# A change to a kernel

A Trainium2 kernel in Tile for eight cores. Each change is traced through the code before it is run; then its result is given, and at the end why.

## The inputs

From the reference program:

~~~python
kernel_name = 'mk_seq_postln_d2_jaxref_r4_bee1ac'
~~~

The reference program's inputs, by name, type and shape, before any split over the cores:

~~~text
L0_attn_x: bfloat16 [4, 1024, 512]
L0_attn_wq: bfloat16 [512, 512]
L0_attn_wk: bfloat16 [512, 512]
L0_attn_wv: bfloat16 [512, 512]
L0_attn_wo: bfloat16 [512, 512]
L0_attn_bo: bfloat16 [512]
L0_ffn_W1: bfloat16 [2048, 512]
L0_ffn_b1: bfloat16 [2048]
L0_ffn_W2: bfloat16 [512, 2048]
L0_ffn_b2: bfloat16 [512]
L1_attn_Wq: bfloat16 [512, 512]
L1_attn_bq: bfloat16 [512]
L1_attn_Wk: bfloat16 [512, 512]
L1_attn_bk: bfloat16 [512]
L1_attn_Wv: bfloat16 [512, 512]
L1_attn_bv: bfloat16 [512]
L1_attn_Wo: bfloat16 [512, 512]
L1_attn_bo: bfloat16 [512]
L1_ffn_W0: bfloat16 [2048, 512]
L1_ffn_bias0: bfloat16 [2048]
L1_ffn_W1: bfloat16 [512, 2048]
L1_ffn_bias1: bfloat16 [512]
~~~

## The kernel

This version passes the check below.

~~~python
import math
import numpy as np
from concourse import mybir, bass
from concourse.libnrt import get_dma_mask_from_physical, PhysicalAddress, logical_to_physical_core_id
F32 = mybir.dt.float32
BF = mybir.dt.bfloat16
FP16 = mybir.dt.float16
ALU = mybir.AluOpType
AF = mybir.ActivationFunctionType
AX = mybir.AxisListType
GROUPS = [list(range(8))]
ALL8 = ("core_a", "core_b", "hbm")
def input_shard_spec():
    return {
        "L0_attn_x": (("core_a", "core_b"), None, None),
        "L0_attn_wq": (None, "hbm"),
        "L0_attn_wk": (None, "hbm"),
        "L0_attn_wv": (None, "hbm"),
        "L0_ffn_W1": (ALL8, None),
        "L0_ffn_W2": (None, ALL8),
        "L1_attn_Wq": (ALL8, None),
        "L1_attn_Wk": (ALL8, None),
        "L1_attn_Wv": (ALL8, None),
        "L1_attn_Wo": (ALL8, None),
        "L1_ffn_W0": (ALL8, None),
        "L1_ffn_W1": (None, ALL8),
    }
class Peers:
    def __init__(self, tc):
        self.tc = tc
    def arms(self):
        return self.tc.SwitchCoreId([mybir.EngineType.Pool], n=128)
    @staticmethod
    def target(arm, rank):
        d = logical_to_physical_core_id(
            arm.logical - arm.logical % 8 + rank, arm.node_id_4, trn_type="TRN2")
        mask = get_dma_mask_from_physical(int(arm) % 128, d)
        return PhysicalAddress.from_phys(d), mask
    @staticmethod
    def incoming(arm, ranks):
        n = 0
        base = arm.logical - arm.logical % 8
        for r in ranks:
            s = logical_to_physical_core_id(base + r, arm.node_id_4, trn_type="TRN2")
            d = logical_to_physical_core_id(arm.logical, arm.node_id_4, trn_type="TRN2")
            n += bin(get_dma_mask_from_physical(s, d)).count("1")
        return n
def kernel(tc, ins, outs):
    nc = tc.nc
    out = outs[0]
    pid = nc.partition_id()
    half = pid % 2
    PE, ACT, DVE, POOL, SP = nc.tensor, nc.scalar, nc.vector, nc.gpsimd, nc.sync
    SCALE = 1.0 / math.sqrt(32.0)
    MAGIC = 12582912.0
    peers = Peers(tc)
    decay = np.exp(-np.arange(1024, dtype=np.float64) / 1024.0)
    dk = decay.reshape(2, 2, 2, 128).transpose(1, 3, 0, 2).reshape(2, 128, 4)
    dec_dram = nc.inline_tensor(
        np.ascontiguousarray(np.concatenate([dk, 1e-6 / dk], axis=2).astype(np.float32)), name="decay_tab")
    eye = np.eye(128, dtype=np.float32)
    bf = mybir.dt.np(BF)
    eyeb_dram = nc.inline_tensor(eye.astype(bf), name="eyeb_tab")
    cm = np.where(np.arange(128)[:, None] <= np.arange(128)[None, :], 3.0e38, 0.0)
    cm_dram = nc.inline_tensor(cm.astype(bf), name="cmask_tab")
    bm = np.zeros((128, 132), dtype=np.float32)
    for j in range(4):
        bm[j * 32:(j + 1) * 32, j * 32:(j + 1) * 32] = 1.0
        bm[j * 32:(j + 1) * 32, 128 + j] = 1.0
    f32_dram = nc.inline_tensor(np.ascontiguousarray(np.concatenate([eye, bm, bm], axis=1)), name="f32_tab")
    with tc.sbuf_pool(name="const", bufs=1) as cst, \
         tc.sbuf_pool(name="wts", bufs=1) as wp, \
         tc.manual_schedule(engines={mybir.EngineType.PE, mybir.EngineType.Activation, mybir.EngineType.DVE}):
        at_cm = tc.sbuf_pool(name="attn", bufs=1)
        at = at_cm.__enter__()
        pool = {}
        ps_cm = tc.psum_pool(name="ps1", bufs=1)
        pool["p"] = ps_cm.__enter__()
        bufs = {"s": 3, "a": 1, "m": 1}
        def psS(shape, dt, name):
            return pool["p"].tile(shape, dt, tag="s", bufs=bufs["s"], name=name)
        def psA(shape, dt, name):
            return pool["p"].tile(shape, dt, tag="a", bufs=bufs["a"], name=name)
        def psM(shape, dt, name):
            return pool["p"].tile(shape, dt, tag="m", bufs=bufs["m"], name=name)
        xin = at.tile([128, 8, 512], BF, name="xin")
        xd = ins["L0_attn_x"]
        def load_x(eng, t0, n):
            eng.dma_start(out=xin[:, t0:t0 + n, :],
                          in_=xd[0, t0 * 128:(t0 + n) * 128, :].rearrange("(t p) d -> p t d", p=128))
        wq = at.tile([128, 4, 256], BF, name="wq")
        wk = at.tile([128, 4, 256], BF, name="wk")
        wv = at.tile([128, 4, 256], BF, name="wv")
        w1n = at.tile([128, 2, 512], BF, name="w1n")
        w2n = at.tile([128, 4, 256], BF, name="w2n")
        qkn = wp.tile([128, 512], BF, name="qkn")
        von = wp.tile([128, 512], BF, name="von")
        f0n = wp.tile([128, 2, 512], BF, name="f0n")
        f1n = wp.tile([128, 4, 256], BF, name="f1n")
        identb = cst.tile([128, 128], BF, name="identb")
        cmask = cst.tile([128, 128], BF, name="cmask")
        f32t = cst.tile([128, 392], F32, name="f32t")
        identf = f32t[:, 0:128]
        bmask = f32t[:, 128:392].rearrange("p (a b) -> p a b", a=2)
        def load_c(eng, tl, nm):
            eng.dma_start(out=tl[:], in_=ins[nm][:, :].rearrange("(c p) d -> p c d", p=128))
        load_x(SP, 0, 2)
        ACT.dma_start(out=identb[:], in_=eyeb_dram[:, :])
        load_c(ACT, wk, "L0_attn_wk")
        load_c(SP, wq, "L0_attn_wq")
        load_c(ACT, w1n, "L0_ffn_W1")
        load_x(SP, 2, 2)
        load_c(ACT, w2n, "L0_ffn_W2")
        load_c(SP, wv, "L0_attn_wv")
        SP.dma_start(out=cmask[:], in_=cm_dram[:, :])
        SP.dma_start(out=f32t[:], in_=f32_dram[:, :])
        load_x(SP, 4, 2)
        load_x(SP, 6, 2)
        SP.dma_start(out=qkn[0:64, :], in_=ins["L1_attn_Wq"][:, :])
        SP.dma_start(out=qkn[64:128, :], in_=ins["L1_attn_Wk"][:, :])
        SP.dma_start(out=von[0:64, :], in_=ins["L1_attn_Wv"][:, :])
        SP.dma_start(out=von[64:128, :], in_=ins["L1_attn_Wo"][:, :])
        load_c(SP, f0n, "L1_ffn_W0")
        load_c(SP, f1n, "L1_ffn_W1")
        bst = cst.tile([36, 128], BF, name="bstage")
        SP.dma_start(out=bst[0:16, :], in_=ins["L0_ffn_b1"][:].rearrange("(c p) -> c p", p=128))
        SP.dma_start(out=bst[16:32, :], in_=ins["L1_ffn_bias0"][:].rearrange("(c p) -> c p", p=128))
        SP.dma_start(out=bst[32:36, :], in_=ins["L1_attn_bq"][:].rearrange("(c p) -> c p", p=128))
        wo = wp.tile([128, 4, 512], BF, name="wo")
        wod = ins["L0_attn_wo"]
        SP.dma_start(out=wo[:, 0:2, :], in_=wod[bass.ds(half * 256, 256), :].rearrange("(c p) d -> p c d", p=128))
        SP.dma_start(out=wo[:, 2:4, :], in_=wod[bass.ds(256 - half * 256, 256), :].rearrange("(c p) d -> p c d", p=128))
        xown = wp.tile([128, 4, 512], BF, name="xown")
        for q in range(2):
            SP.dma_start(out=xown[:, 2 * q:2 * q + 2, :],
                         in_=xd[0, bass.ds(half * 256 + q * 512, 256), :].rearrange("(t p) d -> p t d", p=128))
        brow = cst.tile([1, 5, 512], BF, name="brow")
        for i, nm in enumerate(("L0_attn_bo", "L1_attn_bk", "L1_attn_bv", "L1_attn_bo", "L1_ffn_bias1")):
            SP.dma_start(out=brow[:, i, :], in_=ins[nm][None, :])
        b2bc = cst.tile([128, 512], BF, name="b2bc")
        SP.dma_start(out=b2bc[:], in_=ins["L0_ffn_b2"][:].partition_broadcast(128))
        dtab = cst.tile([128, 8], F32, name="dtab")
        SP.dma_start(out=dtab[:], in_=dec_dram[bass.ds(half, 1), :, :].rearrange("o p c -> (o p) c"))
        ACT.preload_act_table_set("natural_log_exp_and_others")
        ones = cst.tile([128, 512], BF, name="ones")
        DVE.memset(ones[:], 1.0)
        zeros = cst.tile([1, 32], BF, name="zeros")
        DVE.memset(zeros[:], 0.0)
        onesf = cst.tile([128, 128], F32, name="onesf")
        DVE.memset(onesf[:], 1.0)
        epsc = cst.tile([128, 3], F32, name="epsc")
        DVE.memset(epsc[:, 0:1], 1e-5)
        DVE.memset(epsc[:, 1:2], MAGIC)
        DVE.memset(epsc[:, 2:3], -0.5)
        def warm(n):
            pw = psA([128, 512], F32, "warm")
            for _ in range(n):
                PE.matmul(pw[:], lhsT=ones[:, 0:128], rhs=ones[:], start=True, stop=True)
        warm(7)
        xT = at.tile([128, 4, 1024], BF, name="xT")
        KQ = at.tile([128, 2, 2, 1024], BF, name="KQ")
        V = at.tile([128, 8, 256], BF, name="V")
        def make_xT(ch, eng):
            pt = psM([128, 4, 2, 128], BF, "xtp")
            for t in range(2):
                for c in range(4):
                    PE.transpose(pt[:, c, t, :], xin[:, 2 * ch + t, c * 128:(c + 1) * 128], identb[:])
            eng(xT[:, :, ch * 256:(ch + 1) * 256], pt[:].rearrange("p c t w -> p c (t w)"))
        def proj_KQ(g, ch, eng):
            ps = psM([128, 2, 256], F32, "projT")
            for k, w in ((0, wk), (1, wq)):
                for c in range(4):
                    PE.matmul(ps[:, k, :], lhsT=w[:, c, g * 128:(g + 1) * 128],
                              rhs=xT[:, c, ch * 256:(ch + 1) * 256], start=(c == 0), stop=(c == 3))
            eng(KQ[:, g, :, ch * 256:(ch + 1) * 256], ps[:])
        def proj_V(ch, eng):
            ps = psM([128, 2, 256], F32, "projV")
            for t in range(2):
                for c in range(4):
                    PE.matmul(ps[:, t, :], lhsT=xT[:, c, (2 * ch + t) * 128:(2 * ch + t + 1) * 128],
                              rhs=wv[:, c, :], start=(c == 0), stop=(c == 3))
            eng(V[:, 2 * ch:2 * ch + 2, :], ps[:])
        def gather(dst, src, stream):
            with tc.collective(replica_groups=GROUPS, stream=stream, shared_outs=[dst[:]], sems=1) as cc:
                inc = cc.remote_dma_broadcast_einops(dst[:], src[:], remote_sem=cc.sems[0], repeat="R p f -> S p R f")
                cc.wait_inc(cc.sems[0], inc, acquire=[dst[:]])
        am = cst.tile([128, 2], F32, name="am")
        amx = cst.tile([1, 2], F32, name="amx")
        amg = cst.tile([1, 8, 2], F32, name="amg")
        dl = cst.tile([1, 4], F32, name="dl")
        dlb = cst.tile([128, 4], F32, name="dlb")
        sh1 = wp.tile([128, 2048], BF, name="sh1")
        sh2 = wp.tile([128, 1024], BF, name="sh2")
        sh3 = wp.tile([128, 2048], BF, name="sh3")
        WF = wp.tile([128, 8, 2048], BF, name="WF")
        WA = wp.tile([128, 8, 1024], BF, name="WA")
        WG = wp.tile([128, 8, 2048], BF, name="WG")
        T = [at.tile([128, 1024], BF, name="T%d" % i) for i in range(2)]
        wflat = [w1n[:].rearrange("p a b -> p (a b)"), w2n[:].rearrange("p a b -> p (a b)")]
        cp = cst.tile([128, 4], F32, name="cp")
        cnts = cst.tile([1, 4], F32, name="cnts")
        cng = cst.tile([1, 8, 4], F32, name="cng")
        al = cst.tile([1, 4], F32, name="al")
        aln = cst.tile([1, 2, 2], F32, name="aln")
        alb = cst.tile([128, 4], F32, name="alb")
        bcolf = cst.tile([128, 36], F32, name="bcolf")
        def absmax(i):
            DVE.tensor_reduce(am[:, i:i + 1], wflat[i], axis=AX.X, op=ALU.max, apply_absolute_value=True)
        def absmax_send():
            pam = psM([1, 2, 128], F32, "pam")
            for i in range(2):
                PE.transpose(pam[:, i, :], am[:, i:i + 1], identf)
            DVE.tensor_reduce(amx[:], pam[:], axis=AX.X, op=ALU.max)
            gather(amg, amx, "amax")
        def thresholds():
            DVE.tensor_reduce(dl[:, 0:2], amg[:].rearrange("p r k -> p k r"), axis=AX.X, op=ALU.max)
            DVE.tensor_scalar(dl[:, 2:4], dl[:, 0:2], -0.05, None, op0=ALU.mult)
            DVE.tensor_scalar(dl[:, 0:2], dl[:, 0:2], 0.05, None, op0=ALU.mult)
            pdl = psM([128, 4], F32, "pdl")
            PE.matmul(pdl[:], lhsT=onesf[0:1, :], rhs=dl[:], start=True, stop=True)
            DVE.tensor_copy(dlb[:], pdl[:])
        def ternarize(i):
            A = at.tile([128, 1024], BF, name="mA")
            B = at.tile([128, 1024], BF, name="mB")
            DVE.tensor_scalar(A[:], wflat[i], dlb[:, i:i + 1], None, op0=ALU.is_gt)
            DVE.tensor_scalar(B[:], wflat[i], dlb[:, 2 + i:3 + i], None, op0=ALU.is_lt)
            DVE.tensor_tensor(T[i][:], A[:], B[:], op=ALU.subtract)
        def trans_block(dst_aps, src_aps, eng=None):
            pt = psM([128, len(src_aps), 128], BF, "wtp")
            for j, s in enumerate(src_aps):
                PE.transpose(pt[:, j, :], s, identb[:])
            (eng or DVE.tensor_copy)(dst_aps, pt[:])
        def wf1():
            trans_block(sh1[:, 0:1024].rearrange("p (c k) -> p c k", c=8),
                        [T[0][:, h * 512 + c * 128:h * 512 + (c + 1) * 128] for c in range(4) for h in range(2)])
        def wf2():
            trans_block(sh1[:, 1024:2048].rearrange("p (h k) -> p h k", h=8),
                        [T[1][:, o * 256 + h * 128:o * 256 + (h + 1) * 128] for h in range(2) for o in range(4)])
            gather(WF, sh1, "wf")
        s2 = sh2[:].rearrange("p (c m) -> p c m", c=4)
        def wa1():
            trans_block(s2[:, :, 0:128], [qkn[:, c * 128:(c + 1) * 128] for c in range(4)])
        def wa2():
            trans_block(s2[:, :, 128:256], [von[:, c * 128:(c + 1) * 128] for c in range(4)])
            gather(WA, sh2, "wa")
        def wg():
            trans_block(sh3[:, 0:1024].rearrange("p (c k) -> p c k", c=8),
                        [f0n[:, h, c * 128:(c + 1) * 128] for c in range(4) for h in range(2)], ACT.copy)
            trans_block(sh3[:, 1024:2048].rearrange("p (c k) -> p c k", c=8),
                        [f1n[:, o, h * 128:(h + 1) * 128] for h in range(2) for o in range(4)], ACT.copy)
            gather(WG, sh3, "wg")
        def count(i):
            P = at.tile([128, 1024], BF, name="mP")
            DVE.tensor_tensor_reduce(P[:], T[i][:], wflat[i], 1.0, 0.0, ALU.mult, ALU.add, cp[:, 2 * i:2 * i + 1])
            DVE.tensor_tensor_reduce(P[:], T[i][:], T[i][:], 1.0, 0.0, ALU.mult, ALU.add, cp[:, 2 * i + 1:2 * i + 2])
        def count_send():
            pc = psM([1, 4], F32, "pcnt")
            PE.matmul(pc[:], lhsT=onesf[:, 0:1], rhs=cp[:], start=True, stop=True)
            DVE.tensor_copy(cnts[:], pc[:])
            gather(cng, cnts, "cnt")
        def alphas():
            DVE.tensor_reduce(al[:], cng[:].rearrange("p r k -> p k r"), axis=AX.X, op=ALU.add)
            alv = al[:].rearrange("p (i k) -> p i k", k=2)
            DVE.tensor_scalar(aln[:, :, 1:2], alv[:, :, 1:2], 1.0, None, op0=ALU.max)
            DVE.reciprocal(aln[:, :, 1:2], aln[:, :, 1:2])
            DVE.tensor_tensor(aln[:, :, 0:1], alv[:, :, 0:1], aln[:, :, 1:2], op=ALU.mult)
            pal = psM([128, 4], F32, "pal")
            PE.matmul(pal[:], lhsT=onesf[0:1, :], rhs=aln[:].rearrange("p i k -> p (i k)"), start=True, stop=True)
            DVE.tensor_copy(alb[:], pal[:])
            pbc = psM([128, 36], BF, "pbc")
            PE.transpose(pbc[:], bst[:], identb[0:36, 0:36])
            DVE.tensor_copy(bcolf[:], pbc[:])
        x1 = wp.tile([128, 4, 512], FP16, name="x1")
        x1T = wp.tile([128, 4, 512], FP16, name="x1T")
        lnp = wp
        lnst = {}
        def ln_bn(src, k):
            st6 = lnp.tile([128, 6], F32, name="bst6", bufs=4)
            DVE.bn_stats(st6[:], src)
            mv = lnp.tile([128, 2], F32, name="bmv", bufs=4)
            DVE.bn_aggr(mv[:], st6[:])
            lnst[k] = [mv, lnp.tile([128, 1], F32, name="brs", bufs=4)]
        def ln_rs(k, how):
            mv, rs = lnst[k]
            if how == "lnexp":
                ACT.activation(rs[:], mv[:, 1:2], AF.Ln, bias=epsc[:, 0:1])
                ACT.activation(rs[:], rs[:], AF.Exp, scale=-0.5)
            elif how == "rsqrt":
                ACT.activation(rs[:], mv[:, 1:2], AF.Abs_reciprocal_sqrt, bias=epsc[:, 0:1])
            else:
                POOL.tensor_scalar(rs[:], mv[:, 1:2], 1e-5, None, op0=ALU.add)
                POOL.tensor_tensor(rs[:], rs[:], epsc[:, 2:3], op=ALU.pow)
        def ln_ap(dst, src, k):
            mv, rs = lnst[k]
            DVE.tensor_scalar(dst, src, mv[:, 0:1], rs[:], op0=ALU.subtract, op1=ALU.mult)
        def ln_all(dst, src, k, how):
            ln_bn(src, k)
            ln_rs(k, how)
            ln_ap(dst, src, k)
        def transp(dst, src, ident, dt, t, eng):
            pt = psM([128, 4, 128], dt, "trp")
            for c in range(4):
                PE.transpose(pt[:, c, :], src[:, c * 128:(c + 1) * 128], ident[:])
            eng(dst[:, :, t * 128:(t + 1) * 128], pt[:])
        identh = cst.tile([128, 128], FP16, name="identh")
        ctx = at.tile([128, 4, 2, 256], BF, name="ctx")
        cx = wp.tile([128, 2, 4, 256], BF, name="cx")
        def exchange_ctx(qh):
            with tc.collective(replica_groups=GROUPS, stream="ctx%d" % qh, shared_outs=[cx[:, qh, 2:4, :]], sems=1) as cc:
                for arm in peers.arms():
                    me = arm.logical % 8
                    pa, mask = peers.target(arm, me ^ 1)
                    cc.remote_dma(cx[:, qh, 2:4, :], ctx[:, 2 * qh + 1 - me % 2, :, :], remote_sem=cc.sems[0],
                                  pid=pa.pnc, routing_id=pa.rid, dma_engine_mask=mask)
                    cc.wait_inc(cc.sems[0], peers.incoming(arm, [me ^ 1]), acquire=[cx[:, qh, 2:4, :]])
            DVE.tensor_copy(cx[:, qh, 0:2, :].rearrange("p g w -> p (g w)"),
                            ctx[:, bass.ds(half + 2 * qh, 1), :, :].rearrange("p o g w -> p (o g w)"))
        wops = {}
        def wo_mm(t):
            q, w = t // 2, t % 2
            ps = wops[t] = psM([128, 512], F32, "wops")
            PE.matmul(ps[:], lhsT=ones[0:1, 0:128], rhs=brow[:, 0, :], start=True, stop=False)
            PE.matmul(ps[:], lhsT=identb[:], rhs=xown[:, t, :], start=False, stop=False)
            for c in range(4):
                PE.matmul(ps[:], lhsT=cx[:, q, c, w * 128:(w + 1) * 128], rhs=wo[:, c, :], start=False, stop=(c == 3))
        def wo_out(t):
            z = at.tile([128, 512], F32, name="zS", bufs=2)
            DVE.tensor_copy(z[:], wops[t][:])
            wops[t] = z
            ln_bn(z[:], t)
        steps = [(g, qc, kp) for g in range(2) for qc in range(4) for kp in range(qc + 1)]
        Pt = {}
        def scores(i):
            g, qc, kp = steps[i]
            diag = kp == qc
            wid = 384 if diag else 512
            for hp in range(2):
                st = psS([128, 2, 512], F32, "st")
                for k in range(2):
                    off = 128 if diag and k else 0
                    for hh in range(2):
                        r = (hp * 2 + hh) * 32
                        PE.matmul(st[:, hh, k * 256:k * 256 + 256 - off],
                                  lhsT=KQ[r:r + 32, g, 0, (2 * kp + k) * 128:(2 * kp + k + 1) * 128],
                                  rhs=KQ[r:r + 32, g, 1, qc * 256 + off:(qc + 1) * 256],
                                  start=True, stop=True, tile_position=(r, 0))
                P = at.tile([128, 2, 512], BF, name="P", bufs=6)
                ACT.activation(P[:, :, 0:wid], st[:, :, 0:wid], AF.Exp, scale=SCALE)
                Pt[i, hp] = P
        def causal(i):
            g, qc, kp = steps[i]
            if kp == qc:
                for hp in range(2):
                    Pv = Pt[i, hp][:].rearrange("p h (k w) -> p h k w", k=2)[:, :, :, 0:128]
                    DVE.tensor_tensor(Pv, Pv, cmask[:, None, None, :].to_broadcast([128, 2, 2, 128]), op=ALU.min)
        cur = {}
        def values(i):
            g, qc, kp = steps[i]
            diag = kp == qc
            if kp == 0:
                cur["acc"] = psA([128, 2, 256], F32, "acc")
                for h in range(4):
                    PE.matmul(cur["acc"][h * 32:(h + 1) * 32].rearrange("p a b -> p (a b)"), lhsT=zeros[0:1, :],
                              rhs=ones[0:1, :], start=True, stop=False, tile_position=(0, h * 32))
            acc = cur["acc"]
            for w in range(2):
                for k in range(2):
                    off = 128 if diag and k else 0
                    for h in range(4):
                        PE.matmul(acc[h * 32:(h + 1) * 32, w, off:256],
                                  lhsT=ones[:, 0:32] if w else V[:, 2 * kp + k, g * 128 + h * 32:g * 128 + (h + 1) * 32],
                                  rhs=Pt[i, h // 2][:, h % 2, k * 256:k * 256 + 256 - off],
                                  start=False, stop=(diag and k == 1 and w == 1), tile_position=(0, h * 32))
            if not diag:
                return None
            src = acc
            if i + 1 < len(steps):
                src = at.tile([128, 2, 256], F32, name="accS", bufs=2)
                DVE.tensor_copy(src[:], acc[:])
            rec = at.tile([128, 256], F32, name="rec", bufs=2)
            ACT.activation(rec[:], src[:, 1, :], AF.Ln)
            ACT.activation(rec[:], rec[:], AF.Exp, scale=-1.0)
            def finish():
                DVE.tensor_tensor(ctx[:, qc, g, :], src[:, 0, :], rec[:], op=ALU.mult)
            return finish
        dcopy, acopy = DVE.tensor_copy, ACT.copy
        def warmM(n):
            pw = psM([128, 512], F32, "warmM")
            for _ in range(n):
                PE.matmul(pw[:], lhsT=ones[:, 0:128], rhs=ones[:], start=True, stop=True)
        pre = {
            0: [lambda: proj_V(0, dcopy), lambda: make_xT(1, acopy), lambda: proj_KQ(0, 1, dcopy)],
            2: [lambda: make_xT(2, dcopy), lambda: proj_KQ(0, 2, dcopy)],
            5: [lambda: proj_KQ(0, 3, dcopy)],
        }
        fill = {
            0: [lambda: absmax(0)],
            1: [lambda: proj_V(1, dcopy), lambda: absmax(1)],
            2: [absmax_send],
            3: [lambda: proj_V(2, dcopy)],
            4: [lambda: make_xT(3, dcopy), thresholds],
            5: [lambda: ternarize(0)],
            6: [lambda: proj_V(3, dcopy), lambda: ternarize(1)],
            7: [wf1, lambda: warmM(1)],
            8: [wf2, lambda: warmM(1)],
            90: [lambda: proj_KQ(1, 0, dcopy)],
            9: [lambda: proj_KQ(1, 1, dcopy)], 10: [lambda: count(0)],
            11: [lambda: proj_KQ(1, 2, dcopy), lambda: count(1)], 12: [count_send],
            13: [lambda: dcopy(identh[:], identb[:]), lambda: warmM(1)],
            14: [lambda: exchange_ctx(0), lambda: proj_KQ(1, 3, dcopy)],
            15: [wa1, lambda: warmM(1)],
            16: [wa2, lambda: warmM(1)],
            17: [lambda: wo_mm(0), lambda: wo_out(0)],
            18: [lambda: ln_rs(0, "lnexp"), lambda: wo_mm(1), lambda: wo_out(1), lambda: ln_ap(x1[:, 0, :], wops[0][:], 0)],
            19: [lambda: ln_rs(1, "lnexp"), lambda: transp(x1T, x1[:, 0, :], identh, FP16, 0, dcopy),
                 lambda: ln_ap(x1[:, 1, :], wops[1][:], 1)],
        }
        pre[9] = fill.pop(90)
        make_xT(0, acopy)
        proj_KQ(0, 0, acopy)
        scores(0)
        causal(0)
        fin_ = None
        for i in range(len(steps)):
            last = i + 1 == len(steps)
            for f in pre.get(i, ()):
                f()
            if not last:
                scores(i + 1)
            for f in fill.get(i, ()):
                f()
            if fin_:
                fin_()
            fin_ = values(i)
            if not last:
                causal(i + 1)
        fin_()
        exchange_ctx(1)
        transp(x1T, x1[:, 1, :], identh, FP16, 1, dcopy)
        alphas()
        at_cm.__exit__(None, None, None)
        ps_cm.__exit__(None, None, None)
        ps_cm = tc.psum_pool(name="ps2", bufs=1, reuse_waits="tile")
        pool["p"] = ps_cm.__enter__()
        bufs.update({"s": 2, "a": 2, "m": 2})
        lt_cm = tc.sbuf_pool(name="late", bufs=1, reuse_waits="tile")
        wk_ = lt_cm.__enter__()
        def xr(name, dt):
            return wk_.tile([128, 4, 512], dt, name=name)
        def xt(name, dt):
            return wk_.tile([128, 4, 512], dt, name=name, tag="xt", bufs=2)
        WF1 = WF[:, :, 0:1024].rearrange("p r (c h) -> p r c h", c=4)
        WF2 = WF[:, :, 1024:2048].rearrange("p r (h o) -> p r h o", h=2)
        hT = wk_.tile([128, 16, 512], FP16, name="hT")
        def ffn1(xTt, W1v, bias0, scale, hf, r2):
            ps = psS([128, 4, 256], F32, "f1ps")
            for k in range(4):
                for c in range(4):
                    PE.matmul(ps[:, k, :], lhsT=W1v[:, r2 * 2 + k // 2, c, (k % 2) * 128:(k % 2 + 1) * 128],
                              rhs=xTt[:, c, hf * 256:(hf + 1) * 256], start=(c == 0), stop=(c == 3))
            for k in range(4):
                i = r2 * 4 + k
                ACT.activation(hT[:, i, hf * 256:(hf + 1) * 256], ps[:, k, :], AF.Gelu,
                               bias=bcolf[:, bias0 + i:bias0 + i + 1], scale=scale)
        ACT.preload_act_table(AF.Gelu)
        a1 = alb[:, 0:1]
        ffn1(x1T, WF1, 0, a1, 0, 0)
        wo_mm(2)
        ffn1(x1T, WF1, 0, a1, 0, 1)
        wo_mm(3)
        ln_all(x1[:, 2, :], wops[2][:], 2, "pool")
        ffn1(x1T, WF1, 0, a1, 0, 2)
        ln_all(x1[:, 3, :], wops[3][:], 3, "pool")
        transp(x1T, x1[:, 2, :], identh, FP16, 2, dcopy)
        ffn1(x1T, WF1, 0, a1, 0, 3)
        transp(x1T, x1[:, 3, :], identh, FP16, 3, dcopy)
        for r2 in range(4):
            ffn1(x1T, WF1, 0, a1, 1, r2)
        ACT.preload_act_table(AF.Abs_reciprocal_sqrt)
        y = wk_.tile([128, 4, 512], F32, name="y")
        ym = cst.tile([128, 4], F32, name="ym")
        for t in range(4):
            ps = psA([128, 512], F32, "f2ps")
            for i in range(16):
                PE.matmul(ps[:], lhsT=hT[:, i, t * 128:(t + 1) * 128], rhs=WF2[:, i // 2, i % 2, :],
                          start=(i == 0), stop=(i == 15))
            DVE.scalar_tensor_tensor(y[:, t, :], ps[:], alb[:, 2:3], b2bc[:], op0=ALU.mult, op1=ALU.add)
            DVE.tensor_reduce(ym[:, t:t + 1], y[:, t, :], axis=AX.X, op=ALU.max, apply_absolute_value=True)
        ym1 = cst.tile([128, 1], F32, name="ym1")
        DVE.tensor_reduce(ym1[:], ym[:], axis=AX.X, op=ALU.max)
        pym = psM([1, 128], F32, "pym")
        warm(2)
        PE.transpose(pym[:], ym1[:], identf)
        yx = cst.tile([1, 1], F32, name="yx")
        DVE.tensor_reduce(yx[:], pym[:], axis=AX.X, op=ALU.max)
        yg = cst.tile([1, 8, 1], F32, name="yg")
        gather(yg, yx, "ymax")
        wg()
        zps = {}
        def z_x1(t):
            zps[t] = psA([128, 512], F32, "zps")
            PE.matmul(zps[t][:], lhsT=identh[:], rhs=x1[:, t, :], start=True, stop=False)
        def warmS(n):
            pw = psS([128, 512], F32, "warmS")
            for _ in range(n):
                PE.matmul(pw[:], lhsT=ones[:, 0:128], rhs=ones[:], start=True, stop=True)
        z_x1(0)
        z_x1(1)
        warmS(4)
        pys = psM([128, 8], F32, "pys")
        PE.matmul(pys[:], lhsT=onesf[0:1, :], rhs=yg[:].rearrange("p r k -> p (r k)"), start=True, stop=True)
        warmS(4)
        ysb = cst.tile([128, 4], F32, name="ysb")
        DVE.tensor_reduce(ysb[:, 0:1], pys[:], axis=AX.X, op=ALU.max)
        DVE.tensor_scalar(ysb[:, 0:1], ysb[:, 0:1], 1.0 / 7.0, 1e-8, op0=ALU.mult, op1=ALU.add)
        DVE.reciprocal(ysb[:, 1:2], ysb[:, 0:1])
        dhi = cst.tile([128, 128], BF, name="dhi")
        DVE.tensor_scalar(dhi[:], identf, ysb[:, 0:1], None, op0=ALU.mult)
        hib = cst.tile([128, 1], BF, name="hib")
        DVE.tensor_copy(hib[:], ysb[:, 0:1])
        DVE.tensor_tensor(ysb[:, 2:3], ysb[:, 0:1], hib[:], op=ALU.subtract)
        dlo = cst.tile([128, 128], BF, name="dlo")
        DVE.tensor_scalar(dlo[:], identf, ysb[:, 2:3], None, op0=ALU.mult)
        x2, x2T = xr("x2", BF), xt("x2T", BF)
        WAv = WA[:].rearrange("p r (c m) -> p r c m", c=4)
        Kr = wk_.tile([128, 4, 512], BF, name="Kr")
        Vr = wk_.tile([128, 4, 4, 132], BF, name="Vr")
        POOL.memset(Vr[:, :, :, 128:132], 1.0)
        qts = {}
        def q_act(t):
            yt = y[:, t, :]
            ACT.activation(yt, yt, AF.Identity, bias=epsc[:, 1:2], scale=ysb[:, 1:2])
        def q_dve(t):
            qt = qts[t] = wk_.tile([128, 512], BF, name="qt", bufs=4)
            DVE.tensor_scalar(qt[:], y[:, t, :], MAGIC, 7.0, op0=ALU.subtract, op1=ALU.min)
            DVE.tensor_scalar(qt[:], qt[:], -7.0, None, op0=ALU.max)
        def z_q(t):
            PE.matmul(zps[t][:], lhsT=dhi[:], rhs=qts[t][:], start=False, stop=False)
            PE.matmul(zps[t][:], lhsT=dlo[:], rhs=qts[t][:], start=False, stop=True)
        kvps = {}
        def kv(t, k):
            if k == 0:
                kvps[t] = psS([128, 2, 512], F32, "kvps")
            ps = kvps[t]
            b0, m0 = ((1, 64), (2, 128))[k]
            PE.matmul(ps[:, k, :], lhsT=ones[0:1, 0:128], rhs=brow[:, b0, :], start=True, stop=False)
            for c in range(4):
                PE.matmul(ps[:, k, :], lhsT=x2T[:, c, t * 128:(t + 1) * 128],
                          rhs=WAv[:, :, c, m0:m0 + 64], start=False, stop=(c == 3))
        def k_out(t):
            ACT.activation(Kr[:, t, :], kvps[t][:, 0, :], AF.Relu, scale=dtab[:, t:t + 1])
        def v_out(t):
            DVE.tensor_copy(Vr[:, t, :, 0:128], kvps[t][:, 1, :].rearrange("p (m k) -> p m k", m=4))
        def x2_T(t):
            transp(x2T, x2[:, t, :], identb, BF, t, acopy)
        def bn(t):
            ln_bn(zps[t][:], t)
            ln_rs(t, "rsqrt")
        def ap(t):
            ln_ap(x2[:, t, :], zps[t][:], t)
        for t in range(4):
            q_act(t)
        q_dve(0)
        z_q(0)
        q_dve(1)
        z_q(1)
        bn(0)
        q_dve(2)
        ap(0)
        warmS(3)
        x2_T(0)
        z_x1(2)
        z_q(2)
        bn(1)
        q_dve(3)
        ap(1)
        kv(0, 0)
        x2_T(1)
        z_x1(3)
        z_q(3)
        k_out(0)
        bn(2)
        ap(2)
        kv(0, 1)
        kv(1, 0)
        x2_T(2)
        k_out(1)
        v_out(0)
        bn(3)
        ap(3)
        kv(1, 1)
        kv(2, 0)
        x2_T(3)
        k_out(2)
        v_out(1)
        kv(2, 1)
        kv(3, 0)
        k_out(3)
        v_out(2)
        kv(3, 1)
        v_out(3)
        QTl = wk_.tile([128, 4, 512], BF, name="QTl")
        def q_proj(m):
            ps = psM([128, 512], F32, "qps")
            for c in range(4):
                for k in range(2):
                    PE.matmul(ps[k * 64:(k + 1) * 64, :], lhsT=WAv[:, 2 * m + k, c, 0:64], rhs=x2T[:, c, :],
                              start=(c == 0), stop=(c == 3), tile_position=(0, k * 64))
            ACT.activation(QTl[:, m, :], ps[:], AF.Relu, bias=bcolf[:, 32 + m:33 + m])
        q_proj(0)
        kvp = wk_.tile([128, 4, 132], F32, name="kvp")
        for mp in range(2):
            pk = psA([128, 2, 132], F32, "pk")
            for mm in range(2):
                m = mp * 2 + mm
                for t in range(4):
                    PE.matmul(pk[:, mm, :], lhsT=Kr[:, t, m * 128:(m + 1) * 128], rhs=Vr[:, t, m, :],
                              start=(t == 0), stop=(t == 3))
            DVE.tensor_tensor(kvp[:, mp * 2:mp * 2 + 2, :], pk[:], bmask, op=ALU.mult)
        kvr = wk_.tile([128, 4, 132], F32, name="kvr")
        with tc.collective(replica_groups=GROUPS, stream="kv", shared_outs=[kvr[:]], sems=1) as cc:
            for arm in peers.arms():
                me = arm.logical % 8
                pa, mask = peers.target(arm, me ^ 1)
                cc.remote_dma(kvr[:], kvp[:], remote_sem=cc.sems[0],
                              pid=pa.pnc, routing_id=pa.rid, dma_engine_mask=mask)
                cc.wait_inc(cc.sems[0], peers.incoming(arm, [me ^ 1]), acquire=[kvr[:]])
        for m in range(1, 4):
            q_proj(m)
        warmS(2)
        kvb = wk_.tile([128, 4, 132], BF, name="kvb")
        DVE.tensor_tensor(kvb[:], kvp[:], kvr[:], op=ALU.add)
        aoT = xt("aoT", BF)
        x3, x3T = xr("x3", FP16), xt("x3T", FP16)
        aos = []
        for tp in range(2):
            ps = psS([128, 2, 512], F32, "nps")
            pd = psA([128, 2, 16], F32, "dps")
            for tt in range(2):
                t = tp * 2 + tt
                for m in range(4):
                    lq = QTl[:, m, t * 128:(t + 1) * 128]
                    PE.matmul(ps[:, tt, m * 128:(m + 1) * 128], lhsT=lq, rhs=kvb[:, m, 0:128], start=True, stop=True)
                    PE.matmul(pd[:, tt, m * 4:(m + 1) * 4], lhsT=lq, rhs=kvb[:, m, 128:132], start=True, stop=True)
            rd = wk_.tile([128, 2, 16, 1], F32, name="rd", bufs=2)
            DVE.tensor_tensor(rd[:, :, :, 0], pd[:], dtab[:, 4 + 2 * tp:6 + 2 * tp, None].to_broadcast([128, 2, 16]),
                              op=ALU.add)
            DVE.reciprocal(rd[:, :, :, 0], rd[:, :, :, 0])
            for tt in range(2):
                ao = wk_.tile([128, 16, 32], BF, name="ao", bufs=4)
                DVE.tensor_tensor(ao[:], ps[:, tt, :].rearrange("p (h k) -> p h k", k=32),
                                  rd[:, tt].to_broadcast([128, 16, 32]), op=ALU.mult)
                aos.append(ao)
        pos = {}
        def ao_T(t):
            transp(aoT, aos[t][:].rearrange("p h k -> p (h k)"), identb, BF, t, acopy)
        def lwo(t):
            po = pos[t] = psA([128, 512], F32, "lwo")
            PE.matmul(po[:], lhsT=ones[0:1, 0:128], rhs=brow[:, 3, :], start=True, stop=False)
            PE.matmul(po[:], lhsT=identb[:], rhs=x2[:, t, :], start=False, stop=False)
            for c in range(4):
                PE.matmul(po[:], lhsT=aoT[:, c, t * 128:(t + 1) * 128], rhs=WAv[:, :, c, 192:256], start=False, stop=(c == 3))
        def bn3(t, how):
            ln_bn(pos[t][:], t)
            ln_rs(t, how)
        def ap3(t):
            ln_ap(x3[:, t, :], pos[t][:], t)
        WG1 = WG[:, :, 0:1024].rearrange("p r (c h) -> p r c h", c=4)
        WG2 = WG[:, :, 1024:2048].rearrange("p r (h o) -> p r h o", h=2)
        warmS(2)
        ao_T(0)
        ao_T(1)
        lwo(0)
        ao_T(2)
        lwo(1)
        ao_T(3)
        bn3(0, "rsqrt")
        bn3(1, "rsqrt")
        ap3(0)
        lwo(2)
        ap3(1)
        transp(x3T, x3[:, 0, :], identh, FP16, 0, acopy)
        bn3(2, "pool")
        lwo(3)
        transp(x3T, x3[:, 1, :], identh, FP16, 1, acopy)
        bn3(3, "pool")
        ap3(2)
        ap3(3)
        ACT.preload_act_table(AF.Gelu)
        ffn1(x3T, WG1, 16, 1.0, 0, 0)
        transp(x3T, x3[:, 2, :], identh, FP16, 2, dcopy)
        ffn1(x3T, WG1, 16, 1.0, 0, 1)
        transp(x3T, x3[:, 3, :], identh, FP16, 3, dcopy)
        ffn1(x3T, WG1, 16, 1.0, 0, 2)
        ffn1(x3T, WG1, 16, 1.0, 0, 3)
        for r2 in range(4):
            ffn1(x3T, WG1, 16, 1.0, 1, r2)
        ACT.preload_act_table(AF.Abs_reciprocal_sqrt)
        x4 = xr("x4", BF)
        fw = WF[:].rearrange("p (t a) d -> p t (a d)", t=4)
        for t in range(4):
            ps = psA([128, 512], F32, "g2ps")
            PE.matmul(ps[:], lhsT=ones[0:1, 0:128], rhs=brow[:, 4, :], start=True, stop=False)
            PE.matmul(ps[:], lhsT=identh[:], rhs=x3[:, t, :], start=False, stop=False)
            for i in range(16):
                PE.matmul(ps[:], lhsT=hT[:, i, t * 128:(t + 1) * 128], rhs=WG2[:, i // 2, i % 2, :],
                          start=False, stop=(i == 15))
            ln_all(x4[:, t, :], ps[:], t, "rsqrt")
            ft = fw[:, t, :].rearrange("p (r d) -> p r d", r=8)
            r0 = (t // 2) * 512 + (t % 2) * 128
            with tc.collective(replica_groups=GROUPS, stream="out%d" % t, shared_outs=[fw[:, t, :]], sems=1) as cc:
                for arm in tc.SwitchCoreId([mybir.EngineType.Pool, mybir.EngineType.SP], n=128):
                    me = arm.logical % 8
                    if me:
                        pa, mask = peers.target(arm, 0)
                        cc.remote_dma(ft[:, me, :], x4[:, t, :], remote_sem=cc.sems[0],
                                      pid=pa.pnc, routing_id=pa.rid, dma_engine_mask=mask)
                    else:
                        SP.dma_start(out=out[0, r0:r0 + 128, :], in_=x4[:, t, :])
                        cc.wait_entry_barrier(synchronizes=[fw[:, t, :]])
                        cc.wait_inc(cc.sems[0], peers.incoming(arm, range(1, 8)), acquire=[fw[:, t, :]])
                        SP.dma_start(out=out[1:4, r0:r0 + 128, :].rearrange("b w d -> w b d"), in_=ft[:, 2:8:2, :])
                        SP.dma_start(out=out[0:4, r0 + 256:r0 + 384, :].rearrange("b w d -> w b d"), in_=ft[:, 1:8:2, :])
        lt_cm.__exit__(None, None, None)
        ps_cm.__exit__(None, None, None)
~~~

## The check

Each version is built for the chip and then run in the instruction-level simulator with its race detector on. The run must end, and the outputs must be finite and agree with the reference within bounds. A version can fail by a data race, a semaphore race, a deadlock, NaN or inf, wrong values, a read of memory that it has not written, or a refusal by the build. The simulator fills memory that was never written with NaN and refuses most reads of bytes that still belong to an earlier tile. Tile gives a tile its slot at its first write; tiles of one tag take their slots in the order in which the code first writes them, while other ready work may be reordered; a deadlock over slots is found when the kernel is built.

## Change 1, to the kernel above

~~~diff
--- before.py
+++ after.py
@@ -76,7 +76,7 @@
         pool = {}
         ps_cm = tc.psum_pool(name="ps1", bufs=1)
         pool["p"] = ps_cm.__enter__()
-        bufs = {"s": 3, "a": 1, "m": 1}
+        bufs = {"s": 2, "a": 2, "m": 2}
         def psS(shape, dt, name):
             return pool["p"].tile(shape, dt, tag="s", bufs=bufs["s"], name=name)
         def psA(shape, dt, name):
@@ -166,20 +166,25 @@
                 for c in range(4):
                     PE.transpose(pt[:, c, t, :], xin[:, 2 * ch + t, c * 128:(c + 1) * 128], identb[:])
             eng(xT[:, :, ch * 256:(ch + 1) * 256], pt[:].rearrange("p c t w -> p c (t w)"))
-        def proj_KQ(g, ch, eng):
-            ps = psM([128, 2, 256], F32, "projT")
-            for k, w in ((0, wk), (1, wq)):
-                for c in range(4):
-                    PE.matmul(ps[:, k, :], lhsT=w[:, c, g * 128:(g + 1) * 128],
-                              rhs=xT[:, c, ch * 256:(ch + 1) * 256], start=(c == 0), stop=(c == 3))
-            eng(KQ[:, g, :, ch * 256:(ch + 1) * 256], ps[:])
-        def proj_V(ch, eng):
-            ps = psM([128, 2, 256], F32, "projV")
-            for t in range(2):
-                for c in range(4):
-                    PE.matmul(ps[:, t, :], lhsT=xT[:, c, (2 * ch + t) * 128:(2 * ch + t + 1) * 128],
-                              rhs=wv[:, c, :], start=(c == 0), stop=(c == 3))
-            eng(V[:, 2 * ch:2 * ch + 2, :], ps[:])
+        part = {}
+        def proj_KQ(g, ch, k, eng=None):
+            if k == 0:
+                part["kq"] = psM([128, 2, 256], F32, "projT")
+            ps = part["kq"]
+            for c in range(4):
+                PE.matmul(ps[:, k, :], lhsT=(wk, wq)[k][:, c, g * 128:(g + 1) * 128],
+                          rhs=xT[:, c, ch * 256:(ch + 1) * 256], start=(c == 0), stop=(c == 3))
+            if k:
+                (eng or DVE.tensor_copy)(KQ[:, g, :, ch * 256:(ch + 1) * 256], ps[:])
+        def proj_V(ch, t, eng=None):
+            if t == 0:
+                part["v"] = psM([128, 2, 256], F32, "projV")
+            ps = part["v"]
+            for c in range(4):
+                PE.matmul(ps[:, t, :], lhsT=xT[:, c, (2 * ch + t) * 128:(2 * ch + t + 1) * 128],
+                          rhs=wv[:, c, :], start=(c == 0), stop=(c == 3))
+            if t:
+                (eng or DVE.tensor_copy)(V[:, 2 * ch:2 * ch + 2, :], ps[:])
         def gather(dst, src, stream):
             with tc.collective(replica_groups=GROUPS, stream=stream, shared_outs=[dst[:]], sems=1) as cc:
                 inc = cc.remote_dma_broadcast_einops(dst[:], src[:], remote_sem=cc.sems[0], repeat="R p f -> S p R f")
@@ -316,37 +321,33 @@
             DVE.tensor_copy(cx[:, qh, 0:2, :].rearrange("p g w -> p (g w)"),
                             ctx[:, bass.ds(half + 2 * qh, 1), :, :].rearrange("p o g w -> p (o g w)"))
         wops = {}
-        def wo_mm(t):
+        def wo_mm(t, parts=(0, 1)):
             q, w = t // 2, t % 2
-            ps = wops[t] = psM([128, 512], F32, "wops")
-            PE.matmul(ps[:], lhsT=ones[0:1, 0:128], rhs=brow[:, 0, :], start=True, stop=False)
-            PE.matmul(ps[:], lhsT=identb[:], rhs=xown[:, t, :], start=False, stop=False)
-            for c in range(4):
+            if 0 in parts:
+                ps = wops[t] = psM([128, 512], F32, "wops")
+                PE.matmul(ps[:], lhsT=ones[0:1, 0:128], rhs=brow[:, 0, :], start=True, stop=False)
+                PE.matmul(ps[:], lhsT=identb[:], rhs=xown[:, t, :], start=False, stop=False)
+            ps = wops[t]
+            for c in [2 * z + y for z in parts for y in range(2)]:
                 PE.matmul(ps[:], lhsT=cx[:, q, c, w * 128:(w + 1) * 128], rhs=wo[:, c, :], start=False, stop=(c == 3))
-        def wo_out(t):
-            z = at.tile([128, 512], F32, name="zS", bufs=2)
-            DVE.tensor_copy(z[:], wops[t][:])
-            wops[t] = z
-            ln_bn(z[:], t)
-        steps = [(g, qc, kp) for g in range(2) for qc in range(4) for kp in range(qc + 1)]
+        steps = [(g, qc, kp) for qc in range(4) for g in range(2) for kp in range(qc + 1)]
         Pt = {}
-        def scores(i):
+        def scores(i, hp):
             g, qc, kp = steps[i]
             diag = kp == qc
             wid = 384 if diag else 512
-            for hp in range(2):
-                st = psS([128, 2, 512], F32, "st")
-                for k in range(2):
-                    off = 128 if diag and k else 0
-                    for hh in range(2):
-                        r = (hp * 2 + hh) * 32
-                        PE.matmul(st[:, hh, k * 256:k * 256 + 256 - off],
-                                  lhsT=KQ[r:r + 32, g, 0, (2 * kp + k) * 128:(2 * kp + k + 1) * 128],
-                                  rhs=KQ[r:r + 32, g, 1, qc * 256 + off:(qc + 1) * 256],
-                                  start=True, stop=True, tile_position=(r, 0))
-                P = at.tile([128, 2, 512], BF, name="P", bufs=6)
-                ACT.activation(P[:, :, 0:wid], st[:, :, 0:wid], AF.Exp, scale=SCALE)
-                Pt[i, hp] = P
+            st = psS([128, 2, 512], F32, "st")
+            for k in range(2):
+                off = 128 if diag and k else 0
+                for hh in range(2):
+                    r = (hp * 2 + hh) * 32
+                    PE.matmul(st[:, hh, k * 256:k * 256 + 256 - off],
+                              lhsT=KQ[r:r + 32, g, 0, (2 * kp + k) * 128:(2 * kp + k + 1) * 128],
+                              rhs=KQ[r:r + 32, g, 1, qc * 256 + off:(qc + 1) * 256],
+                              start=True, stop=True, tile_position=(r, 0))
+            P = at.tile([128, 2, 512], BF, name="P", bufs=8)
+            ACT.activation(P[:, :, 0:wid], st[:, :, 0:wid], AF.Exp, scale=SCALE)
+            Pt[i, hp] = P
         def causal(i):
             g, qc, kp = steps[i]
             if kp == qc:
@@ -371,72 +372,60 @@
                                   lhsT=ones[:, 0:32] if w else V[:, 2 * kp + k, g * 128 + h * 32:g * 128 + (h + 1) * 32],
                                   rhs=Pt[i, h // 2][:, h % 2, k * 256:k * 256 + 256 - off],
                                   start=False, stop=(diag and k == 1 and w == 1), tile_position=(0, h * 32))
-            if not diag:
-                return None
-            src = acc
-            if i + 1 < len(steps):
-                src = at.tile([128, 2, 256], F32, name="accS", bufs=2)
-                DVE.tensor_copy(src[:], acc[:])
-            rec = at.tile([128, 256], F32, name="rec", bufs=2)
-            ACT.activation(rec[:], src[:, 1, :], AF.Ln)
-            ACT.activation(rec[:], rec[:], AF.Exp, scale=-1.0)
-            def finish():
-                DVE.tensor_tensor(ctx[:, qc, g, :], src[:, 0, :], rec[:], op=ALU.mult)
-            return finish
+            if diag:
+                rec = at.tile([128, 256], F32, name="rec", bufs=2)
+                DVE.reciprocal(rec[:], acc[:, 1, :])
+                DVE.tensor_tensor(ctx[:, qc, g, :], acc[:, 0, :], rec[:], op=ALU.mult)
         dcopy, acopy = DVE.tensor_copy, ACT.copy
-        def warmM(n):
-            pw = psM([128, 512], F32, "warmM")
-            for _ in range(n):
-                PE.matmul(pw[:], lhsT=ones[:, 0:128], rhs=ones[:], start=True, stop=True)
-        pre = {
-            0: [lambda: proj_V(0, dcopy), lambda: make_xT(1, acopy), lambda: proj_KQ(0, 1, dcopy)],
-            2: [lambda: make_xT(2, dcopy), lambda: proj_KQ(0, 2, dcopy)],
-            5: [lambda: proj_KQ(0, 3, dcopy)],
+        def ln_bnw(t):
+            ln_bn(wops[t][:], t)
+        def ln_apw(t):
+            ln_ap(x1[:, t, :], wops[t][:], t)
+        def U(f, *a, **k):
+            return lambda: f(*a, **k)
+        fill = {
+            0: ([U(make_xT, 1, acopy), U(absmax, 0)],
+                [U(proj_KQ, 0, 1, 0), U(proj_KQ, 0, 1, 1), U(proj_V, 0, 0), U(proj_V, 0, 1)]),
+            1: ([U(proj_KQ, 1, 1, 0), U(proj_KQ, 1, 1, 1), U(absmax, 1)], [U(proj_V, 1, 0), U(proj_V, 1, 1)]),
+            2: ([U(absmax_send)], [U(make_xT, 2, dcopy)]),
+            3: ([U(proj_KQ, 0, 2, 0)], [U(proj_KQ, 0, 2, 1)]),
+            4: ([U(proj_KQ, 1, 2, 0)], [U(proj_KQ, 1, 2, 1)]),
+            5: ([U(proj_V, 2, 0)], [U(proj_V, 2, 1)]),
+            6: ([U(make_xT, 3, dcopy)], [U(thresholds), U(ternarize, 0)]),
+            7: ([U(exchange_ctx, 0), U(proj_KQ, 0, 3, 0)], [U(proj_KQ, 0, 3, 1), U(ternarize, 1)]),
+            8: ([U(wf1)], []),
+            9: ([U(wf2)], [U(proj_KQ, 1, 3, 0)]),
+            10: ([U(proj_KQ, 1, 3, 1)], [U(count, 0), U(wa1)]),
+            11: ([U(wa2)], [U(proj_V, 3, 0)]),
+            12: ([U(proj_V, 3, 1)], [U(wo_mm, 0, (0,)), U(count, 1)]),
+            13: ([U(wo_mm, 0, (1,)), U(ln_bnw, 0)], [U(wo_mm, 1, (0,)), U(count_send)]),
+            14: ([U(wo_mm, 1, (1,)), U(ln_rs, 0, "lnexp"), U(ln_bnw, 1)], [U(ln_apw, 0), U(dcopy, identh[:], identb[:])]),
+            15: ([U(ln_rs, 1, "lnexp")], [U(ln_apw, 1), U(transp, x1T, x1[:, 0, :], identh, FP16, 0, dcopy)]),
+            16: ([], [U(transp, x1T, x1[:, 1, :], identh, FP16, 1, dcopy)]),
         }
-        fill = {
-            0: [lambda: absmax(0)],
-            1: [lambda: proj_V(1, dcopy), lambda: absmax(1)],
-            2: [absmax_send],
-            3: [lambda: proj_V(2, dcopy)],
-            4: [lambda: make_xT(3, dcopy), thresholds],
-            5: [lambda: ternarize(0)],
-            6: [lambda: proj_V(3, dcopy), lambda: ternarize(1)],
-            7: [wf1, lambda: warmM(1)],
-            8: [wf2, lambda: warmM(1)],
-            90: [lambda: proj_KQ(1, 0, dcopy)],
-            9: [lambda: proj_KQ(1, 1, dcopy)], 10: [lambda: count(0)],
-            11: [lambda: proj_KQ(1, 2, dcopy), lambda: count(1)], 12: [count_send],
-            13: [lambda: dcopy(identh[:], identb[:]), lambda: warmM(1)],
-            14: [lambda: exchange_ctx(0), lambda: proj_KQ(1, 3, dcopy)],
-            15: [wa1, lambda: warmM(1)],
-            16: [wa2, lambda: warmM(1)],
-            17: [lambda: wo_mm(0), lambda: wo_out(0)],
-            18: [lambda: ln_rs(0, "lnexp"), lambda: wo_mm(1), lambda: wo_out(1), lambda: ln_ap(x1[:, 0, :], wops[0][:], 0)],
-            19: [lambda: ln_rs(1, "lnexp"), lambda: transp(x1T, x1[:, 0, :], identh, FP16, 0, dcopy),
-                 lambda: ln_ap(x1[:, 1, :], wops[1][:], 1)],
-        }
-        pre[9] = fill.pop(90)
         make_xT(0, acopy)
-        proj_KQ(0, 0, acopy)
-        scores(0)
-        causal(0)
-        fin_ = None
-        for i in range(len(steps)):
-            last = i + 1 == len(steps)
-            for f in pre.get(i, ()):
+        for k in range(2):
+            proj_KQ(0, 0, k, acopy)
+        scores(0, 0)
+        scores(0, 1)
+        for k in range(2):
+            proj_KQ(1, 0, k, acopy)
+        n = len(steps)
+        for i in range(n + 1):
+            fa, fb = fill.get(i, ((), ()))
+            if i + 1 < n:
+                scores(i + 1, 0)
+            if i:
+                values(i - 1)
+            for f in fa:
                 f()
-            if not last:
-                scores(i + 1)
-            for f in fill.get(i, ()):
+            if i + 1 < n:
+                scores(i + 1, 1)
+            if i < n:
+                causal(i)
+            for f in fb:
                 f()
-            if fin_:
-                fin_()
-            fin_ = values(i)
-            if not last:
-                causal(i + 1)
-        fin_()
         exchange_ctx(1)
-        transp(x1T, x1[:, 1, :], identh, FP16, 1, dcopy)
         alphas()
         at_cm.__exit__(None, None, None)
         ps_cm.__exit__(None, None, None)
~~~

### Trace

1. The diff, hunk by hunk.
 - `bufs` becomes `{"s": 2, "a": 2, "m": 2}`: the slots of the PSUM tags in pool `ps1`.
 - `proj_KQ` and `proj_V` are split into halves. The PSUM tile is kept in `part` between the halves (tag `m`).
 - `wo_mm` takes `parts`. `wo_out` and its SBUF copy `zS` are removed.
 - `steps` now has `qc` outermost. `scores` takes `hp`; tag `P` goes from 6 to 8 buffers.
 - `values` ends with a DVE reciprocal and multiply straight from `acc` (tag `a`). `accS`, the ACT Ln/Exp pair and `finish` are removed.
 - `warmM` and `pre` are removed. `ln_bnw`, `ln_apw` and `U` are added, and `fill` becomes pairs `(fa, fb)`.
 - The main loop runs to `n` inclusive with `values(i - 1)`. The trailing `transp` of x1 row 1 moves into `fill[16]`.

2. PSUM space. An `st` tile is [128,2,512] F32, 4 KiB per partition, or two banks. Two of them take 4 banks, `a` takes 2 and `m` takes 2, so 8 in all. The Trainium skill's PSUM page gives 8 banks of 2 KiB. The largest `m` tiles, [128,512] F32 and [128,8,128] BF, are one bank each. This fits.

3. SBUF in `at`. `P` gains 2 × 2 KiB. `accS` (2 × 2 KiB) and `zS` (2 × 2 KiB) go away. The total falls by 4 KiB.

4. Are projections written before they are read under the new order? The steps are 0 = (g0,qc0), 1 = (g1,qc0), 2-3 = (g0,qc1), 4-5 = (g1,qc1), 6-8, 9-11 for qc2, 12-15, 16-19 for qc3.
 - `scores(1)` at i=0 needs KQ g1 chunk 0, written before the loop.
 - `scores(2)` at i=1 needs g0 chunk 1, in `fb` of 0. `scores(4)` at i=3 needs g1 chunk 1, in `fa` of 1.
 - `scores(6)` at i=5 needs g0 chunk 2, finished at 3. `scores(9)` at i=8 needs g1 chunk 2, finished at 4.
 - `scores(12)` at i=11 needs g0 chunk 3, finished at 7. `scores(16)` at i=15 needs g1 chunk 3, finished in `fa` of 10.
 - V chunk 0 is ready at 0 for `values(0)` at 1; chunk 1 at 1 for `values(3)` at 4; chunk 2 at 5 for `values(8)` at 9; chunk 3 in `fa` of 12 for `values(15)` at 16.
 All writes come first.

5. Tag `P`. At iteration i the live tiles are those of steps i-1, i and the first half of i+1, at most 5 before `values(i-1)` finishes, against 8 slots. `causal(i)` stands in iteration i and `values(i)` in i+1, so the mask precedes its use, also for i=0 and i=19.

6. Tag `a`. `acc` lives from `kp == 0` to the two DVE reads at `diag`. The next `acc` takes the other slot, and the one after waits for reads already earlier in the code. `DVE.tensor_tensor(ctx[:, qc, g, :], acc[:, 0, :], rec[:], op=ALU.mult)` has one PSUM input and one SBUF input, within the PSUM page's rule of at most one PSUM tensor input to VectorE. This holds.

7. `exchange_ctx(0)` in `fa` of 7 needs ctx rows qc0 and qc1 for both g. The last, step 5, is written by `values(5)` at i=6. `exchange_ctx(1)` follows the loop, after `values(19)` at i=20. `wo_mm(0, (0,))` at 12 comes after the exchange at 7. Its list `[2 * z + y for z in parts for y in range(2)]` gives c = 0,1, then 2,3 in the other half, with one `start=True` and `stop` at c=3.

8. Do open `m` tiles ever exceed two slots? `tc.manual_schedule(engines={PE, Activation, DVE})`, in short form, keeps each of those three engines in code order, so a slot must be freed by work that does not stand, in its engine's order, behind the first write that needs it or behind work that waits for that write.
 - i=0 to 2: each `m` tile is written and copied or reduced before the next two are needed.
 - i=3 to 7: one `projT` or `projV` stays open from `fa` to `fb`; no other `m` tile comes between. `xtp`, `pdl` at 6 close at once.
 - i=8, 9: `wtp` closes; `projT` for (1,3) opens in `fb` of 9 and closes in `fa` of 10. `wtp` of wa1 and wa2 close.
 - i=11, 12: `projV` for chunk 3 opens in `fb` of 11 and closes in `fa` of 12.
 - i=12 `fb`: `wo_mm(0, (0,))` opens `wops[0]`. One open.
 - i=13 `fa`: `wo_mm(0, (1,))` and `ln_bnw(0)`. `wops[0]` is still to be read.
 - i=13 `fb`: `wo_mm(1, (0,))` opens `wops[1]`. Two open. Then `count_send` asks for a third.

9. When is `wops[0]` freed? The earlier `wo_out` copied to `zS` and replaced `wops[t]`, which freed PSUM at once. Now `ln_apw` does `ln_ap(x1[:, t, :], wops[t][:], t)`, reading the PSUM tile itself. For t=0 that stands in `fb` of 14, for t=1 in `fb` of 15. So both `m` slots are held past i=13.

10. What does `count_send` do? `pc = psM([1, 4], F32, "pcnt")` takes its slot at `PE.matmul(pc[:], ...)`, then `DVE.tensor_copy(cnts[:], pc[:])`. The cycle:
 - the PE matmul into `pc` waits for the release of `wops[0]`;
 - that release waits for `ln_apw(0)` on DVE;
 - `ln_apw(0)` stands after `tensor_copy(cnts[:], pc[:])` in DVE order;
 - that copy waits for the PE matmul into `pc`.
 A second cycle goes through PE for the other slot: `wops[1]` needs `wo_mm(1, (1,))`, which stands behind the `pc` matmul on PE. Neither slot can come free.

11. Could the order inside the pair rescue it? `13: (..., [U(wo_mm, 1, (0,)), U(count_send)])` runs left to right, so `wops[1]` takes its slot before `pc`. Tiles of one tag are first written in code order, so `pc` cannot take an earlier slot. Nor is the pool larger: `bufs["m"]` is 2 until `bufs.update`, which stands after the loop and also gives 2. The cycle stands.

12. Remaining places. At 14, `transp` needs `identh`; its copy `dcopy(identh[:], identb[:])` is in `fb` of 14, ahead of 15. `ln_rs(0)` in 14 follows `ln_bnw(0)` in 13. No use of `warmM`, `wo_out` or `fin_` remains, and the later `wo_mm(2)`, `wo_mm(3)` use the default `parts`. `alphas` comes after the count gather.

13. Weighing. Reads, space and operands close. The one fault is certain on every schedule that keeps code order on PE and DVE: three `m` tiles alive over two slots at i=13, with the only releases behind the blocked instructions. The forecast is a deadlock over slots, found when the kernel is built.

Verdict before the run: it deadlocks (chance of passing: 4 in 100).

### Result

The version deadlocked.

~~~text
concourse.bass_interp.DeadlockException: Deadlock detected!
Tile pcnt_1209 (needed by I-1210, InstMatmult from kernel.py::263) is waiting for a slot of tag 'm' of pool 'ps1' (bufs=2); all of that tag's slots are held by wops_1154, wops_1204.
If the tiles on a line above must be live at the same time, raise bufs= for their tag or give some of them another tag.
Core 0, ins I-1211, InstTensorCopy from kernel.py::264 deadlocked waiting for instruction I-1210, InstMatmult from kernel.py::263 to complete in instruction I-1211
Core 0, ins I-1215, InstRemoteDMABroadcastHostgenTriggerAnt from kernel.py::190 deadlocked waiting for instruction I-1211, InstTensorCopy from kernel.py::264 to complete in instruction I-1215
Core 0, ins I-1216, InstRemoteWaitInc from kernel.py::191 deadlocked waiting for instruction I-1215, InstRemoteDMABroadcastHostgenTriggerAnt from kernel.py::190 to complete in instruction I-1216
Core 0, ins I-1218, InstMatmult from kernel.py::344 deadlocked waiting for instruction I-1210, InstMatmult from kernel.py::263 to start in instruction I-1218
Core 0, ins I-1219, InstMatmult from kernel.py::344 deadlocked waiting for instruction I-1218, InstMatmult from kernel.py::344 to start in instruction I-1219
Core 0, ins I-1220, InstMatmult from kernel.py::344 deadlocked waiting for instruction I-1219, InstMatmult from kernel.py::344 to start in instruction I-1220
Core 0, ins I-1221, InstMatmult from kernel.py::344
~~~

## Trying a fix

Step 10 found this fault. `pcnt_1209`, needed by matmul I-1210, waits for tag `m` of pool `ps1`, whose two slots `wops_1154` (t=0) and `wops_1204` (t=1) hold. The repair runs `count_send` before `wops[1]` opens, keeping both changed `wo_mm` halves.

~~~diff
--- before.py
+++ after.py
@@ -399,5 +399,5 @@
             11: ([U(wa2)], [U(proj_V, 3, 0)]),
             12: ([U(proj_V, 3, 1)], [U(wo_mm, 0, (0,)), U(count, 1)]),
-            13: ([U(wo_mm, 0, (1,)), U(ln_bnw, 0)], [U(wo_mm, 1, (0,)), U(count_send)]),
+            13: ([U(wo_mm, 0, (1,)), U(ln_bnw, 0)], [U(count_send), U(wo_mm, 1, (0,))]),
             14: ([U(wo_mm, 1, (1,)), U(ln_rs, 0, "lnexp"), U(ln_bnw, 1)], [U(ln_apw, 0), U(dcopy, identh[:], identb[:])]),
             15: ([U(ln_rs, 1, "lnexp")], [U(ln_apw, 1), U(transp, x1T, x1[:, 0, :], identh, FP16, 0, dcopy)]),
~~~

At i=13 `pc` takes the slot beside `wops[0]`; its DVE copy frees it before `wops[1]` opens. `cp` is complete from `count(1)` in iteration 12. `ln_apw(0)` at 14 frees a slot before the `transp` at 15, so at most two `m` tiles live. No space total moves. The remaining risk is a fault in the later part or in the collectives that the build deadlock hid; it is modest. Chance of passing: 85 in 100.

The patched version passed the check.

The pass confirms that moving `count_send` ahead of `wo_mm(1, (0,))` cures the fault for the check, and that no second fault stood behind it there; the patched version was not run on a chip. The first half of `wo_mm(1)` now waits on PE for the copy out of `pc`. Placing `count_send` after `U(ln_apw, 0)` at 14 would also leave a slot, untested.

## Why change 1 failed

A PSUM slot is freed only after its tile's last access, and under `tc.manual_schedule` PE and DVE each keep code order, so that access must not stand, in its engine's order, behind the write that waits for the slot or behind work that waits for that write. The check's statement and the trace's reading of the schedule give this rule. Before the change `wo_out` copied each `wops` tile to `zS` at once, so one `m` slot was enough.

On a chip. The build stops while the instructions are being ordered, so no program exists and nothing reaches a chip.

The trace in hindsight. Steps 8 to 11 decided it, and they hold: they counted the open `m` tiles per iteration, placed the last PSUM reads in `ln_apw`, and closed the cycle through `count_send`. Step 11 also pointed towards the repair, by asking about the order inside the pair at 13: as written it could not help, and the patched version swaps it. The pass bears out, for the check, what the trace found on projection order, `P` and `acc`.

To carry over. When a change drops the SBUF copy of a PSUM tile, follow that tile to its new last read. On engines kept in code order, compare with `bufs` the largest number of tiles of its tag that are open at once up to that read; a tile whose last read already stands earlier in the code, like `pc` in the patched version, no longer counts.
